# A change to a kernel

A Trainium2 kernel in Tile for eight cores. Each change is traced through the code before it is run; then its result is given, and at the end why.

## The inputs

From the reference program:

~~~python
kernel_name = 'mk_conv_seq_d2_conv_nchw256_8c2a18'
~~~

The reference program's inputs, by name, type and shape, before any split over the cores:

~~~text
x: bfloat16 [4, 256, 56, 56]
L0_conv_w1: bfloat16 [128, 256]
L0_conv_b1: bfloat16 [128]
L0_conv_g1: bfloat16 [128]
L0_conv_be1: bfloat16 [128]
L0_conv_w2: bfloat16 [128, 4, 3, 3]
L0_conv_b2: bfloat16 [128]
L0_conv_g2: bfloat16 [128]
L0_conv_be2: bfloat16 [128]
L0_conv_w3: bfloat16 [32, 256, 4]
L0_conv_b3: bfloat16 [32, 256]
L0_conv_g3: bfloat16 [32, 256]
L0_conv_be3: bfloat16 [32, 256]
L0_conv_g4: bfloat16 [256]
L0_conv_be4: bfloat16 [256]
L1_conv_Wq: bfloat16 [256, 256]
L1_conv_Wk: bfloat16 [256, 256]
L1_conv_Wv: bfloat16 [256, 256]
L1_conv_gamma: bfloat16 [1]
~~~

## The kernel

This version passes the check below.

~~~python
import ml_dtypes
import numpy as np
from concourse import bass, mybir
from concourse.libnrt import (
    PhysicalAddress,
    get_dma_mask_from_physical,
    logical_to_physical_core_id,
)
F32 = mybir.dt.float32
BF = mybir.dt.bfloat16
AF = mybir.ActivationFunctionType
OP = mybir.AluOpType
AX = mybir.AxisListType
ET = mybir.EngineType
GROUPS = [list(range(8))]
NPOS = 12544.0
NCH = 4
CW = 392
OWN = 1568
KEYS = 3136
MT = 25
EPS = 1e-5
ACT_PATHS = 20
SHIFT = 5.75
DEN_MIN = 1e-30
DEN_MAX = 1e36
def input_shard_spec():
    return {"x": (("core_a", "core_b"), None, None, None)}
def _consts():
    k = np.arange(128)
    f = np.zeros((128, 128 + 32 + 8 + 4 + 2 + 9 + 4), np.float32)
    f[:, 0:128] = np.eye(128)
    f[:, 128:160] = k[:, None] // 4 == np.arange(32)[None, :]
    f[:, 160:168] = (k[:, None] // 4) % 8 == np.arange(8)[None, :]
    f[:, 168:172] = k[:, None] % 4 == np.arange(4)[None, :]
    def sel(n, scale):
        i = np.arange(8 * n)
        return (i[:, None] % n == np.arange(n)[None, :]) * np.asarray(scale, np.float32)[None, :]
    f[0:16, 172:174] = sel(2, [-1 / 8, 1 / 8])
    f[0:72, 174:183] = sel(9, [1 / NPOS] * 8 + [-1 / NPOS])
    f[0:32, 183:187] = sel(4, [-1 / 8, 1 / 8, -1 / 8, 1 / 8])
    e = np.zeros((32, 5, 128), np.float32)
    for h in range(4):
        e[np.arange(32), h, 4 * np.arange(32) + h] = 1.0
    e[:, 4, :] = e[:, 0:4, :].sum(1)
    b = np.zeros((128, 128 + 128 + 512 + 640), np.float32)
    b[:, 0:128] = np.eye(128)
    b[:, 128:256] = k[:, None] // 4 == k[None, :] // 4
    for j in range(4):
        b[4 * (k // 4) + j, 256 + 128 * j + k] = 1.0
    b[:32, 768:1408] = e.reshape(32, 640)
    m = np.zeros((2, 128, 2), np.float32)
    m[0, :, 1] = 1.0
    m[1, :, 0] = 1.0
    return f, b.astype(ml_dtypes.bfloat16), m
def _peer_sends(tc, cc, src, dst, sem):
    for arm in tc.SwitchCoreId([ET.Pool], n=128):
        me = arm.pa.phys
        pa = PhysicalAddress.from_phys(me ^ 1)
        cc.remote_dma(
            dst, src, remote_sem=sem, pid=pa.pnc, routing_id=pa.rid,
            dma_engine_mask=get_dma_mask_from_physical(me, me ^ 1),
        )
def kernel(tc, ins, outs):
    nc = tc.nc
    out = outs[0]
    x = ins["x"]
    cf, cb, cm = _consts()
    cf_d = nc.inline_tensor(cf, name="cf32")
    cb_d = nc.inline_tensor(cb, name="cbf16")
    cm_d = nc.inline_tensor(cm, name="cmask")
    half = nc.sync.partition_id() % 2
    with tc.tile_pool(name="main", bufs=1) as P:
        X = P.tile([128, 2, 28, 56], BF, name="X")
        XH = P.tile([128, 2, 2, 56], BF, name="XH")
        w1n = P.tile([128, 256], BF, name="w1n")
        CF = P.tile([128, 187], F32, name="CF")
        CB = P.tile([128, 1408], BF, name="CB")
        CM = P.tile([128, 2], F32, name="CM")
        w2n = P.tile([128, 36], BF, name="w2n")
        nc.scalar.dma_start(out=w1n[:], in_=ins["L0_conv_w1"][:, :])
        nc.scalar.dma_start(out=CB[:, 0:256], in_=cb_d[:, 0:256])
        for s in range(2):
            own = x[:, :, bass.ds(half * 28 + 14 * s, 14), :].rearrange("o (k p) h w -> p (o k) h w", p=128)
            nc.sync.dma_start(out=X[:, :, 14 * s:14 * s + 14, :], in_=own)
        nc.scalar.dma_start(out=CF[:], in_=cf_d[:, :])
        nc.scalar.dma_start(out=w2n[:], in_=ins["L0_conv_w2"][:, :, :, :].rearrange("k i a b -> k (i a b)"))
        for s in range(2):
            row = x[:, :, bass.ds(half * 27 + 28 * s, 1), :].rearrange("o (k p) h w -> p (o k) (h w)", p=128)
            nc.sync.dma_start(out=XH[:, :, s, :], in_=row)
        def vec(name, n, tag):
            t = P.tile([128, n], BF, name=tag + "b")
            nc.sync.dma_start(out=t[:], in_=ins[name][:].rearrange("(k p) -> p k", p=128))
            return t
        def widen(t, tag):
            f = P.tile(list(t.shape), F32, name=tag)
            nc.vector.tensor_copy(out=f[:], in_=t[:])
            return f
        bf = {n: vec("L0_conv_" + n, 1, n) for n in ("g1", "be1")}
        nc.sync.dma_start(out=CM[:], in_=cm_d[bass.ds(half, 1), :, :].rearrange("o p f -> p (o f)"))
        bf.update({n: vec("L0_conv_" + n, 1, n) for n in ("g2", "be2")})
        w3n = P.tile([32, 256, 4], BF, name="w3n")
        nc.scalar.dma_start(out=w3n[:], in_=ins["L0_conv_w3"][:, :, :])
        nc.scalar.dma_start(out=CB[:, 256:1408], in_=cb_d[:, 256:1408])
        g3n = P.tile([32, 2, 256], BF, name="g3n")
        nc.scalar.dma_start(out=g3n[:, 0, :], in_=ins["L0_conv_g3"][:, :])
        nc.scalar.dma_start(out=g3n[:, 1, :], in_=ins["L0_conv_be3"][:, :])
        bf.update({n: vec("L0_conv_" + n, 2, n) for n in ("g4", "be4")})
        Wn = P.tile([128, 3, 2, 256], BF, name="Wn")
        for i, n in enumerate(("L1_conv_Wq", "L1_conv_Wk", "L1_conv_Wv")):
            nc.sync.dma_start(out=Wn[:, i], in_=ins[n][:, :].rearrange("(k p) c -> p k c", p=128))
        gam = P.tile([128, 1], BF, name="gam")
        nc.sync.dma_start(out=gam[:], in_=ins["L1_conv_gamma"][:].unsqueeze(0).broadcast_to([128, 1]))
        idf = CF[:, 0:128]
        mask = CF[:, 128:160]
        mask8 = CF[:, 160:168]
        e4 = CF[:, 168:172]
        SEL = {2: CF[0:16, 172:174], 9: CF[0:72, 174:183], 4: CF[0:32, 183:187]}
        idb = CB[:, 0:128]
        gsum = CB[:, 128:256]
        def pick(j):
            return CB[:, 256 + 128 * j:384 + 128 * j]
        def sel(h):
            return CB[0:32, 768 + h * 128:768 + (h + 1) * 128]
        Y1 = P.tile([128, 30, 58], BF, name="Y1")
        nc.gpsimd.memset(Y1[:, :, 0:58:57], 0.0)
        Y2 = P.tile([128, 13, 128], BF, name="Y2")
        Y2f = Y2[:].rearrange("p a b -> p (a b)")
        nc.gpsimd.memset(Y2[:, 12, :], 0.0)
        ones = P.tile([128, 128], BF, name="ones")
        nc.vector.memset(ones[:], 1.0)
        eps = P.tile([128, 1], F32, name="eps")
        nc.vector.memset(eps[:], EPS)
        nc.scalar.preload_act_table_set("natural_log_exp_and_others")
        def rsqrt(out, in_, scale=1.0):
            nc.scalar.activation(out=out, in_=in_, func=AF.Ln, bias=eps[:], scale=scale)
            nc.scalar.activation(out=out, in_=out, func=AF.Exp, scale=-0.5)
        def all_send(ps, stat, k, tag):
            tp = ps.tile([128, 512], F32, name="ps")
            nc.tensor.transpose(tp[0:k, 0:128], stat, idf)
            snd = P.tile([k, 128], F32, name="snd" + tag)
            rcv = P.tile([8 * k, 128], F32, name="rcv" + tag)
            nc.vector.tensor_copy(out=snd[:], in_=tp[0:k, 0:128])
            with tc.collective(replica_groups=GROUPS, shared_outs=[rcv[:]], sems=1) as cc:
                inc = cc.remote_dma_broadcast_einops(rcv[:], snd[:], remote_sem=cc.sems[0], repeat="R p f -> S (R p) f")
                cc.wait_inc(cc.sems[0], inc, acquire=[rcv[:]])
            return rcv
        def all_sum(ps, rcv, k, tag):
            o = ps.tile([128, 512], F32, name="ps")
            nc.tensor.matmul(o[:, 0:k], lhsT=rcv[:], rhs=SEL[k], start=True, stop=True)
            t = P.tile([128, k], F32, name="tot" + tag)
            nc.vector.tensor_copy(out=t[:], in_=o[:, 0:k])
            return t
        def bn_coeffs(t, g, be, w, tag, meanwhile=None):
            nv = P.tile([128, w], F32, name="nv" + tag)
            a = P.tile([128, w], F32, name="a" + tag)
            d = P.tile([128, w], F32, name="d" + tag)
            for i in range(w):
                nc.vector.scalar_tensor_tensor(out=nv[:, i:i + 1], in0=t[:, 2 * i:2 * i + 1], scalar=t[:, 2 * i:2 * i + 1], in1=t[:, 2 * i + 1:2 * i + 2], op0=OP.mult, op1=OP.subtract)
            rsqrt(a[:], nv[:], -1.0)
            if meanwhile:
                meanwhile()
            nc.vector.tensor_tensor(out=a[:], in0=a[:], in1=g[:], op=OP.mult)
            for i in range(w):
                nc.vector.scalar_tensor_tensor(out=d[:, i:i + 1], in0=a[:, i:i + 1], scalar=t[:, 2 * i:2 * i + 1], in1=be[:, i:i + 1], op0=OP.mult, op1=OP.add)
            return a, d
        def finish_stats(st, tag):
            mv = P.tile([128, 2], F32, name="mv" + tag)
            nc.vector.bn_aggr(out=mv[:], in_=st[:])
            nc.vector.scalar_tensor_tensor(out=mv[:, 1:2], in0=mv[:, 0:1], scalar=mv[:, 0:1], in1=mv[:, 1:2], op0=OP.mult, op1=OP.add)
            return mv
        def local_stats(parts, tag):
            st = P.tile([128, len(parts), 6], F32, name="st" + tag)
            for i, p in enumerate(parts):
                nc.vector.bn_stats(out=st[:, i, :], in_=p)
            return finish_stats(st, tag)
        def affine_relu(eng, out, in_, a, d):
            if eng is nc.scalar:
                nc.scalar.activation(out=out, in_=in_, func=AF.Relu, bias=d, scale=a)
            else:
                nc.vector.tensor_scalar(out=out, in0=in_, scalar1=a, scalar2=d, op0=OP.mult, op1=OP.add)
                nc.vector.tensor_scalar(out=out, in0=out, scalar1=0.0, scalar2=None, op0=OP.max)
        w1T = P.tile([128, 2, 128], BF, name="w1T")
        BD = P.tile([128, 9, 32, 4], BF, name="BD")
        w2T = P.tile([128, 9, 128], BF, name="w2T")
        W3T = P.tile([128, 256], BF, name="W3T")
        GW = P.tile([128, 256], F32, name="GW")
        WW = P.tile([128, 4, 256], BF, name="WW")
        be3T = P.tile([128, 2, 32], F32, name="be3T")
        mu0 = P.tile([128, 2], F32, name="mu0")
        W3E = P.tile([128, 8, 256], BF, name="W3E")
        dT = P.tile([128, 2, 32], F32, name="dT")
        ndT = P.tile([128, 2, 32], F32, name="ndT")
        cst = P.tile([128, 2], F32, name="cst")
        WvT = P.tile([128, 2, 256], F32, name="WvT")
        BT = P.tile([128, 2, 256], BF, name="BT")
        nS = P.tile([128, 1], F32, name="nS")
        with (
            tc.psum_pool(name="psA", bufs=2) as ps,
            tc.psum_pool(name="psP", bufs=1) as psp,
            tc.psum_pool(name="psY", bufs=5) as psy,
            tc.manual_schedule(engines={ET.PE, ET.Activation, ET.DVE}),
        ):
            for t in range(9):
                nc.gpsimd.tensor_tensor(
                    out=BD[:, t], in0=w2n[:].rearrange("p (i t) -> p t i", t=9)[:, t:t + 1, :].broadcast_to([128, 32, 4]),
                    in1=mask.unsqueeze(2).broadcast_to([128, 32, 4]), op=OP.mult)
            tp = ps.tile([128, 1024], BF, name="ps")
            for k in range(2):
                nc.tensor.transpose(tp[:, k * 128:(k + 1) * 128], w1n[:, k * 128:(k + 1) * 128], idb)
            nc.vector.tensor_copy(out=w1T[:], in_=tp[:, 0:256].rearrange("p (a b) -> p a b", a=2))
            y1 = []
            for t in range(4):
                y = psy.tile([128, 512], F32, name="y")
                for k in range(2):
                    nc.tensor.matmul(y[:, 0:CW], lhsT=w1T[:, k, :], rhs=X[:, k, 7 * t:7 * t + 7, :].rearrange("p a b -> p (a b)"), start=(k == 0), stop=(k == 1))
                y1.append(y)
            yh = psy.tile([128, 512], F32, name="y")
            for k in range(2):
                nc.tensor.matmul(yh[:, 0:112], lhsT=w1T[:, k, :], rhs=XH[:, k, :, :].rearrange("p a b -> p (a b)"), start=(k == 0), stop=(k == 1))
            mv1 = local_stats([y[:, 0:CW] for y in y1], "1")
            rcv1 = all_send(ps, mv1[:], 2, "1")
            g1, be1 = widen(bf["g1"], "g1f"), widen(bf["be1"], "be1f")
            for t0, n in ((0, 8), (8, 1)):
                tp = psp.tile([128, 1024], BF, name="pp")
                for t in range(n):
                    nc.tensor.transpose(tp[:, t * 128:(t + 1) * 128], BD[:, t0 + t].rearrange("p a b -> p (a b)"), idb)
                nc.scalar.copy(out=w2T[:, t0:t0 + n, :], in_=tp[:, 0:n * 128].rearrange("p (a b) -> p a b", b=128))
            T1 = all_sum(ps, rcv1, 2, "1")
            w3p = psp.tile([128, 512], F32, name="pp")
            for h in range(4):
                nc.tensor.matmul(w3p[:, 0:256], lhsT=sel(h), rhs=w3n[:, :, h], start=(h == 0), stop=(h == 3))
            nc.tensor.matmul(w3p[:, 256:512], lhsT=sel(4), rhs=g3n[:, 0, :], start=True, stop=True)
            a1, d1 = bn_coeffs(T1, g1, be1, 1, "1", lambda: nc.vector.tensor_copy(out=W3T[:], in_=w3p[:, 0:256]))
            am = P.tile([128, 2], F32, name="am")
            dm = P.tile([128, 2], F32, name="dm")
            nc.gpsimd.tensor_scalar(out=am[:], in0=CM[:], scalar1=a1[:], scalar2=None, op0=OP.mult)
            nc.gpsimd.tensor_scalar(out=dm[:], in0=CM[:], scalar1=d1[:], scalar2=None, op0=OP.mult)
            def halo(s):
                affine_relu(nc.scalar, Y1[:, 29 * s, 1:57], yh[:, 56 * s:56 * s + 56], am[:, s:s + 1], dm[:, s:s + 1])
            for t in range(4):
                affine_relu(nc.vector if t % 2 else nc.scalar, Y1[:, 1 + 7 * t:8 + 7 * t, 1:57], y1[t][:, 0:CW].rearrange("p (a b) -> p a b", b=56), a1[:], d1[:])
                if t % 2 == 0:
                    halo(t // 2)
            nc.vector.tensor_tensor(out=GW[:], in0=w3p[:, 256:512], in1=W3T[:], op=OP.mult)
            zc = []
            st2 = P.tile([128, 4, 6], F32, name="st2")
            for t in range(4):
                z = psy.tile([128, 512], F32, name="y")
                for tap in range(9):
                    ky, kx = tap // 3, tap % 3
                    nc.tensor.matmul(z[:, 0:CW].rearrange("p (a b) -> p a b", b=56), lhsT=w2T[:, tap, :], rhs=Y1[:, 7 * t + ky:7 * t + ky + 7, kx:kx + 56], start=(tap == 0), stop=(tap == 8))
                zc.append(z)
                if t in (0, 1):
                    wj = psp.tile([128, 512], F32, name="pp")
                    for j in range(2):
                        nc.tensor.matmul(wj[:, 256 * j:256 * j + 256], lhsT=pick(2 * t + j), rhs=W3T[:], start=True, stop=True)
                if t == 2:
                    tp = psp.tile([128, 1024], BF, name="pp")
                    for i in range(2):
                        for k in range(2):
                            nc.tensor.transpose(tp[:, (2 * i + k) * 32:(2 * i + k) * 32 + 32], g3n[:, i, k * 128:(k + 1) * 128], idb[0:32, 0:32])
                nc.vector.bn_stats(out=st2[:, t, :], in_=z[:, 0:CW])
                if t in (0, 1):
                    nc.vector.tensor_tensor(out=WW[:, 2 * t:2 * t + 2, :], in0=wj[:].rearrange("p (a b) -> p a b", a=2), in1=W3T[:].unsqueeze(1).broadcast_to([128, 2, 256]), op=OP.mult)
                if t == 2:
                    mu = P.tile([128, 2, 32], F32, name="mu")
                    nc.vector.tensor_copy(out=be3T[:], in_=tp[:, 64:128].rearrange("p (k q) -> p k q", k=2))
                    nc.scalar.activation(out=mu[:], in_=tp[:, 0:64].rearrange("p (k q) -> p k q", k=2), func=AF.Abs, scale=0.8)
                    nc.vector.tensor_tensor(out=mu[:], in0=mu[:], in1=be3T[:], op=OP.add)
                    nc.vector.tensor_reduce(out=mu0[:], in_=mu[:], axis=AX.X, op=OP.add)
            mv2 = finish_stats(st2, "2")
            rcv2 = all_send(ps, mv2[:], 2, "2")
            g2, be2 = widen(bf["g2"], "g2f"), widen(bf["be2"], "be2f")
            g4, be4 = widen(bf["g4"], "g4f"), widen(bf["be4"], "be4f")
            gamf = widen(gam, "gamf")
            g4s = P.tile([128, 2], BF, name="g4s")
            nc.vector.tensor_tensor(out=g4s[:], in0=g4[:], in1=g4[:], op=OP.mult)
            T2 = all_sum(ps, rcv2, 2, "2")
            tp2 = psp.tile([128, 1024], BF, name="pp")
            for k in range(2):
                for m in range(2):
                    nc.tensor.transpose(tp2[:, m * 256 + k * 128:m * 256 + k * 128 + 128], Wn[:, 2, k, m * 128:(m + 1) * 128], idb)
            a2, d2 = bn_coeffs(T2, g2, be2, 1, "2")
            for t in range(4):
                affine_relu(nc.vector if t % 2 else nc.scalar, Y2f[:, CW * t:CW * t + CW], zc[t][:, 0:CW], a2[:], d2[:])
            YT = P.tile([128, 13, 129], BF, name="YT")
            nc.gpsimd.memset(YT[:], 1.0)
            gp = psy.tile([128, 512], F32, name="y")
            def gram(t0, n):
                for t in range(t0, t0 + n):
                    rows = 128 if t < 12 else 32
                    nc.tensor.matmul(gp[:, 0:129], lhsT=YT[0:rows, t, 0:128], rhs=YT[0:rows, t, :], start=(t == 0), stop=(t == 12))
            groups = ((0, 3), (3, 3), (6, 3), (9, 4))
            for i, (t0, n) in enumerate(groups):
                tp = ps.tile([128, 1024], BF, name="ps")
                for t in range(n):
                    nc.tensor.transpose(tp[:, t * 128:t * 128 + 128], Y2[:, t0 + t, :], idb)
                src = tp[:, 0:n * 128].rearrange("p (a b) -> p a b", b=128)
                if i % 2 == 0:
                    nc.scalar.copy(out=YT[:, t0:t0 + n, 0:128], in_=src)
                else:
                    nc.vector.tensor_copy(out=YT[:, t0:t0 + n, 0:128], in_=src)
                if i:
                    gram(*groups[i - 1])
            gram(*groups[-1])
            gm = P.tile([128, 32, 4], F32, name="gm")
            g9 = P.tile([128, 9], F32, name="g9")
            sh = P.tile([128, 1], BF, name="sh")
            nc.scalar.copy(out=sh[:], in_=gp[:, 128:129])
            mr = ps.tile([128, 512], F32, name="ps")
            for j in range(4):
                nc.tensor.matmul(mr[:, j:j + 1], lhsT=pick(j), rhs=sh[:], start=True, stop=True)
            nc.vector.tensor_tensor(out=gm[:], in0=gp[:, 0:128].rearrange("p (g j) -> p g j", j=4), in1=mask.unsqueeze(2).broadcast_to([128, 32, 4]), op=OP.mult)
            nc.vector.tensor_copy(out=g9[:, 8:9], in_=gp[:, 128:129])
            nc.vector.tensor_reduce(out=g9[:, 0:4], in_=gm[:].rearrange("p g j -> p j g"), axis=AX.X, op=OP.add)
            nc.vector.tensor_copy(out=g9[:, 4:8], in_=mr[:, 0:4])
            rcv3 = all_send(ps, g9[:], 9, "3")
            nc.vector.tensor_scalar(out=WvT[:], in0=tp2[:, 0:512].rearrange("p (a b) -> p a b", a=2), scalar1=gamf[:], scalar2=None, op0=OP.mult)
            bp = psp.tile([128, 512], F32, name="pp")
            for k in range(2):
                nc.tensor.matmul(bp[:, 0:256], lhsT=Wn[:, 0, k, 0:128], rhs=Wn[:, 1, k, :], start=(k == 0), stop=(k == 1))
            T9 = all_sum(ps, rcv3, 9, "3")
            for k in range(2):
                nc.tensor.matmul(bp[:, 256:512], lhsT=Wn[:, 0, k, 128:256], rhs=Wn[:, 1, k, :], start=(k == 0), stop=(k == 1))
            C4 = P.tile([128, 4], F32, name="C4")
            nc.vector.scalar_tensor_tensor(out=C4[:], in0=T9[:, 4:8], scalar=T9[:, 8:9], in1=T9[:, 0:4], op0=OP.mult, op1=OP.add)
            CG = P.tile([128, 4, 128], BF, name="CG")
            qm = ps.tile([128, 512], F32, name="ps")
            for j in range(4):
                if j == 1:
                    nc.scalar.activation(out=CG[:, j, :], in_=gsum, func=AF.Copy, scale=C4[:, j:j + 1])
                else:
                    nc.vector.tensor_scalar(out=CG[:, j, :], in0=gsum, scalar1=C4[:, j:j + 1], scalar2=None, op0=OP.mult)
            for n, j in enumerate((0, 2, 1, 3)):
                nc.tensor.matmul(qm[:, 0:256], lhsT=CG[:, j, :], rhs=WW[:, j, :], start=(n == 0), stop=(n == 3))
            MD = P.tile([128, 2, 32], BF, name="MD")
            nc.vector.tensor_scalar(out=MD[:, 0, :], in0=mask, scalar1=T9[:, 8:9], scalar2=None, op0=OP.mult)
            nc.vector.scalar_tensor_tensor(out=MD[:, 1, :], in0=mask, scalar=T9[:, 8:9], in1=MD[:, 0, :], op0=OP.mult, op1=OP.subtract)
            nc.vector.tensor_copy(out=BT[:], in_=bp[:].rearrange("p (a b) -> p a b", a=2))
            R3 = P.tile([128, 256], F32, name="R3")
            A3 = P.tile([128, 256], BF, name="A3")
            rsqrt(R3[:], qm[:, 0:256])
            nc.vector.tensor_tensor(out=A3[:], in0=R3[:], in1=GW[:], op=OP.mult)
            for q in range(8):
                nc.vector.tensor_scalar(out=W3E[:, q, :], in0=A3[:], scalar1=mask8[:, q:q + 1], scalar2=None, op0=OP.mult)
            dp = ps.tile([128, 512], F32, name="ps")
            for k in range(2):
                for i in range(2):
                    nc.tensor.matmul(dp[:, k * 32:k * 32 + 32], lhsT=A3[:, k * 128:(k + 1) * 128], rhs=MD[:, i, :], start=(i == 0), stop=(i == 1))
            nc.vector.tensor_tensor(out=dT[:], in0=be3T[:], in1=dp[:, 0:64].rearrange("p (k q) -> p k q", k=2), op=OP.add)
            nc.vector.tensor_scalar(out=ndT[:], in0=dT[:], scalar1=-1.0, scalar2=None, op0=OP.mult)
        on_act = [(p * ACT_PATHS) // 32 != ((p + 1) * ACT_PATHS) // 32 for p in range(32)]
        nc.vector.tensor_scalar(out=cst[:], in0=mu0[:], scalar1=-0.5, scalar2=None, op0=OP.mult)
        dsel = P.tile([128, 2, 32], F32, name="dsel")
        for p in range(32):
            if on_act[4 * (p % 8) + p // 8]:
                nc.gpsimd.memset(dsel[:, :, p:p + 1], 0.0)
            else:
                nc.gpsimd.tensor_copy(out=dsel[:, :, p:p + 1], in_=dT[:, :, p:p + 1])
        dsum = P.tile([128, 2], F32, name="dsum")
        nc.vector.tensor_reduce(out=dsum[:], in_=dsel[:], axis=AX.X, op=OP.add)
        nc.vector.tensor_tensor(out=cst[:], in0=cst[:], in1=dsum[:], op=OP.add)
        SQ = P.tile([128, 2, 256], BF, name="SQ")
        nc.gpsimd.tensor_tensor(out=SQ[:], in0=BT[:], in1=BT[:], op=OP.mult)
        RC = P.tile([128, NCH, 8, CW], F32, name="RC")
        zt = P.tile([128, CW], F32, name="zt")
        nc.gpsimd.tensor_scalar(out=zt[:], in0=W3E[:, 6:8, :].rearrange("p a b -> p (a b)")[:, 0:CW], scalar1=0.0, scalar2=None, op0=OP.mult)
        for j in range(NCH):
            nc.sync.dma_start(out=RC[:, j], in_=zt[:].unsqueeze(1).broadcast_to([128, 8, CW]))
        V = P.tile([128, 2, OWN], BF, name="V")
        VP = P.tile([128, 2, OWN], BF, name="VP")
        vs = P.tile([128, 2, 2, 2], F32, name="vs")
        with (
            tc.psum_pool(name="psZ", bufs=4) as psz,
            tc.sbuf_pool(name="relu", bufs=6) as RP,
            tc.sbuf_pool(name="accp", bufs=2) as AP_,
        ):
            for cc in range(2):
                for hf in range(2):
                    n0 = hf * 784
                    acc = AP_.tile([128, 784], F32, name="acc")
                    pa = AP_.tile([128, 784], F32, name="pa")
                    da = AP_.tile([128, 784], BF, name="da")
                    prev, na = X[:, cc, 14 * hf:14 * hf + 14, :].rearrange("p a b -> p (a b)"), 0
                    first = {}
                    for i in range(32):
                        p = 8 * (i % 4) + i // 4
                        g = 32 * (p // 8)
                        z = psz.tile([128, 2, 512], F32, name="z")
                        for j in range(2):
                            nc.tensor.matmul(z[:, j, 0:CW], lhsT=W3E[g:g + 32, p % 8, cc * 128:(cc + 1) * 128], rhs=Y2f[g:g + 32, n0 + j * CW:n0 + (j + 1) * CW], start=True, stop=True)
                        if on_act[i]:
                            r = RP.tile([128, 784], BF, name="r")
                            nc.scalar.activation(out=r[:].rearrange("p (a b) -> p a b", a=2), in_=z[:, :, 0:CW], func=AF.Relu, bias=dT[:, cc, p:p + 1], scale=1.0)
                            pool = na % 2 == 0
                            eng, t = (nc.gpsimd, pa) if pool else (nc.vector, da)
                            if pool not in first:
                                first[pool] = r[:]
                            else:
                                eng.tensor_tensor(out=t[:], in0=first[pool], in1=r[:], op=OP.add)
                                first[pool] = t[:]
                            na += 1
                        else:
                            nc.vector.scalar_tensor_tensor(out=acc[:].rearrange("p (a b) -> p a b", a=2), in0=z[:, :, 0:CW], scalar=ndT[:, cc, p:p + 1], in1=prev.rearrange("p (a b) -> p a b", a=2), op0=OP.max, op1=OP.add)
                            prev = acc[:]
                    nc.vector.tensor_tensor(out=acc[:], in0=acc[:], in1=da[:], op=OP.add)
                    vv = V[:, cc, n0:n0 + 784]
                    nc.vector.scalar_tensor_tensor(out=vv, in0=pa[:], scalar=cst[:, cc:cc + 1], in1=acc[:], op0=OP.add, op1=OP.add, accum_out=vs[:, cc, 0, hf:hf + 1])
                    sq = RP.tile([128, 784], BF, name="sq")
                    nc.scalar.activation(out=sq[:], in_=vv, func=AF.Square, accum_out=vs[:, cc, 1, hf:hf + 1])
        VT = P.tile([128, MT, 256], BF, name="VT")
        VX = P.tile([128, 2, 64], BF, name="VX")
        def key_tile(t, k):
            if t < 12:
                return V[:, k, 128 * t:128 * t + 128]
            if t < 24:
                return VP[:, k, 128 * t - 1504:128 * t - 1376]
            return VX[:, k, :]
        a4 = d4 = None
        with tc.collective(replica_groups=GROUPS, shared_outs=[VP[:]], sems=1, alternate_barrier_sems=True) as cc:
            _peer_sends(tc, cc, V[:], VP[:], cc.sems[0])
            cc.wait_inc(cc.sems[0], 16, acquire=[VP[:]])
        X1 = P.tile([128, 2, OWN], BF, name="X1")
        Gq = P.tile([128, 2, OWN], BF, name="Gq")
        Rs = P.tile([128, 2, OWN], F32, name="Rs")
        Wo = P.tile([128, 2, 256], BF, name="Wo")
        with tc.psum_pool(name="psB", bufs=4) as ps:
            mv4 = P.tile([128, 2, 2], F32, name="mv4")
            nc.vector.tensor_reduce(out=mv4[:], in_=vs[:], axis=AX.X, op=OP.add)
            nc.vector.tensor_scalar(out=mv4[:], in0=mv4[:], scalar1=1.0 / OWN, scalar2=None, op0=OP.mult)
            rcv4 = all_send(ps, mv4[:].rearrange("p a b -> p (a b)"), 4, "4")
            sp = ps.tile([128, 512], F32, name="ps")
            for m in range(2):
                for k in range(2):
                    nc.tensor.matmul(sp[:, m:m + 1], lhsT=SQ[:, k, m * 128:(m + 1) * 128], rhs=g4s[:, k:k + 1], start=(k == 0), stop=(k == 1))
            sg = P.tile([128, 2], BF, name="sg")
            nc.vector.tensor_tensor(out=sg[:], in0=g4s[:], in1=sp[:, 0:2], op=OP.mult)
            sp2 = ps.tile([128, 512], F32, name="ps")
            for k in range(2):
                nc.tensor.matmul(sp2[:, 0:1], lhsT=ones[:], rhs=sg[:, k:k + 1], start=(k == 0), stop=(k == 1))
            nc.scalar.activation(out=nS[:], in_=sp2[:, 0:1], func=AF.Ln, bias=eps[:], scale=SHIFT * SHIFT)
            nc.scalar.activation(out=nS[:], in_=nS[:], func=AF.Exp, scale=0.5)
            nc.vector.tensor_scalar(out=nS[:], in0=nS[:], scalar1=-1.0, scalar2=None, op0=OP.mult)
            T4 = all_sum(ps, rcv4, 4, "4")
            a4, d4 = bn_coeffs(T4, g4, be4, 2, "4")
            for k in range(2):
                nc.vector.tensor_copy(out=VX[:, k, 0:32], in_=V[:, k, OWN - 32:])
                nc.vector.tensor_copy(out=VX[:, k, 32:64], in_=VP[:, k, 0:32])
            for t in range(MT):
                tp = ps.tile([128, 1024], BF, name="tp")
                rows = 64 if t == MT - 1 else 128
                for k in range(2):
                    nc.tensor.transpose(tp[0:rows, k * 128:(k + 1) * 128], key_tile(t, k), idb)
                eng = nc.vector if t % 2 else nc.scalar
                (eng.tensor_copy if t % 2 else eng.copy)(out=VT[0:rows, t, :], in_=tp[0:rows, 0:256])
            for k in range(2):
                nc.vector.tensor_scalar(out=X1[:, k, :], in0=V[:, k, :], scalar1=a4[:, k:k + 1], scalar2=d4[:, k:k + 1], op0=OP.mult, op1=OP.add)
                nc.vector.tensor_scalar(out=Wo[:, k, :], in0=WvT[:, k, :], scalar1=a4[:, k:k + 1], scalar2=None, op0=OP.mult)
            cp = ps.tile([128, 512], F32, name="ps")
            for m in range(2):
                for k in range(2):
                    nc.tensor.matmul(cp[:, m:m + 1], lhsT=WvT[:, k, m * 128:(m + 1) * 128], rhs=d4[:, k:k + 1], start=(k == 0), stop=(k == 1))
            co = P.tile([128, 2], F32, name="co")
            nc.vector.tensor_copy(out=co[:], in_=cp[:, 0:2])
            for j in range(NCH):
                for m in range(2):
                    q = ps.tile([128, 512], F32, name="ps")
                    for k in range(2):
                        nc.tensor.matmul(q[:, 0:CW], lhsT=BT[:, k, m * 128:(m + 1) * 128], rhs=X1[:, k, j * CW:(j + 1) * CW], start=(k == 0), stop=(k == 1))
                    nc.scalar.activation(out=Gq[:, m, j * CW:(j + 1) * CW], in_=q[:, 0:CW], func=AF.Copy, scale=a4[:, m:m + 1])
            for k in range(2):
                nc.vector.tensor_scalar(out=Rs[:, k, :], in0=X1[:, k, :], scalar1=co[:, k:k + 1], scalar2=None, op0=OP.add)
        OT = P.tile([128, NCH, 2, CW], BF, name="OT")
        RCb = RC[:].bitcast(BF)
        DR = P.tile([1, NCH, 2], F32, name="DR")
        def normalize(j, U, da, psm, DN, fast):
            c0 = j * CW
            db = DN.tile([128, 2, CW], BF, name="db")
            nc.vector.tensor_scalar(out=db[:], in0=da[:], scalar1=1e-36, scalar2=None, op0=OP.max)
            dn = psm.tile([128, 512], F32, name="mm")
            for i in range(2):
                nc.tensor.matmul(dn[:, 0:CW], lhsT=ones[:], rhs=db[:, i, :], start=(i == 0), stop=(i == 1))
            rd = DN.tile([128, CW], F32, name="rd")
            nc.vector.reciprocal(out=rd[:], in_=dn[:, 0:CW])
            un = DN.tile([128, 2, CW], BF, name="un")
            nc.vector.tensor_tensor(out=un[:], in0=U[:, :, 0:CW], in1=rd[:].unsqueeze(1).broadcast_to([128, 2, CW]), op=OP.mult)
            for m in range(2):
                o = psm.tile([128, 512], F32, name="mm")
                for k in range(2):
                    nc.tensor.matmul(o[:, 0:CW], lhsT=Wo[:, k, m * 128:(m + 1) * 128], rhs=un[:, k, :], start=(k == 0), stop=(k == 1))
                nc.vector.tensor_tensor(out=OT[:, j, m, :], in0=o[:, 0:CW], in1=Rs[:, m, c0:c0 + CW], op=OP.add)
            if fast:
                nc.vector.tensor_reduce(out=DR[:, j, 0:1], in_=dn[0:1, 0:CW], axis=AX.X, op=OP.max)
                nc.vector.tensor_reduce(out=DR[:, j, 1:2], in_=dn[0:1, 0:CW], axis=AX.X, op=OP.min)
        def attend(j, pse, psu, psm, PT, DN, NR=None, row1=None):
            c0 = j * CW
            U = psu.tile([128, 2, 512], F32, name="U")
            da = DN.tile([128, 2, CW], F32, name="da")
            for t2 in range(13):
                e = pse.tile([128, 2, 512], F32, name="e")
                pt = PT.tile([128, 2, CW], BF, name="pt")
                ts = [t for t in (2 * t2, 2 * t2 + 1) if t < MT]
                for i, t in enumerate(ts):
                    n_rows = min(128, KEYS - 128 * t)
                    for k in range(2):
                        nc.tensor.matmul(e[0:n_rows, i, 0:CW], lhsT=key_tile(t, k), rhs=Gq[:, k, c0:c0 + CW], start=(k == 0), stop=(k == 1 and NR is None))
                    if NR is not None:
                        nc.tensor.matmul(e[0:n_rows, i, 0:CW], lhsT=row1[:, 0:n_rows], rhs=NR[:], start=False, stop=True)
                w = len(ts)
                rows = min(128, KEYS - 128 * ts[-1])
                if NR is None:
                    nc.scalar.activation(out=pt[0:rows, 0:w, :], in_=e[0:rows, 0:w, 0:CW], func=AF.Exp, bias=nS[0:rows, :])
                else:
                    nc.scalar.activation(out=pt[0:rows, 0:w, :], in_=e[0:rows, 0:w, 0:CW], func=AF.Exp)
                if t2 == 0:
                    nc.vector.tensor_copy(out=da[:], in_=pt[:])
                else:
                    nc.vector.tensor_tensor(out=da[0:rows, 0:w, :], in0=da[0:rows, 0:w, :], in1=pt[0:rows, 0:w, :], op=OP.add)
                for i, t in enumerate(ts):
                    n_rows = min(128, KEYS - 128 * t)
                    for m in range(2):
                        nc.tensor.matmul(U[:, m, 0:CW], lhsT=VT[0:n_rows, t, m * 128:(m + 1) * 128], rhs=pt[0:n_rows, i, :], start=(t == 0), stop=(t == MT - 1))
            return U, da
        def store(j, r):
            b, hh = r // 2, r % 2
            dst = out[b:b + 1, :, 28 * hh + 7 * j:28 * hh + 7 * j + 7, :].rearrange("o (k p) h w -> p (o k) (h w)", p=128)
            nc.sync.dma_start(out=dst, in_=RCb[:, j, r, :].rearrange("p (a b) -> p a b", a=2))
        with (
            tc.psum_pool(name="psE", bufs=2) as pse,
            tc.psum_pool(name="psU", bufs=1) as psu,
            tc.psum_pool(name="psM", bufs=2) as psm,
            tc.sbuf_pool(name="pt", bufs=4) as PT,
            tc.sbuf_pool(name="dn", bufs=2) as DN,
            tc.collective(replica_groups=GROUPS, shared_outs=[RC[:]], sems=NCH, alternate_barrier_sems=True) as cc,
        ):
            for j in range(NCH):
                U, da = attend(j, pse, psu, psm, PT, DN)
                normalize(j, U, da, psm, DN, True)
                for arm in tc.SwitchCoreId([ET.Pool], n=256):
                    r = arm.logical % 8
                    me = int(arm) % 128
                    to = logical_to_physical_core_id(arm.logical - r, arm.node_id_4, trn_type="TRN2")
                    pa = PhysicalAddress.from_phys(to)
                    cc.remote_dma(
                        RCb[:, j, r, :], OT[:, j].rearrange("p a b -> p (a b)"), remote_sem=cc.sems[j],
                        pid=pa.pnc, routing_id=pa.rid, dma_engine_mask=get_dma_mask_from_physical(me, to))
                    if r == 0:
                        cc.wait_inc(cc.sems[j], 4 * 16 + 4 * 8, acquire=[RC[:, j]])
        for j in range(NCH):
            for r in range(8):
                store(j, r)
        fs = P.tile([1, 8], F32, name="fs")
        fr = P.tile([1, 8, 8], F32, name="fr")
        f2 = P.tile([1, 2], F32, name="f2")
        fi = P.tile([1, 1], mybir.dt.int32, name="fi")
        nc.vector.memset(fs[:], 0.0)
        nc.vector.tensor_reduce(out=f2[:, 0:1], in_=DR[:, :, 0], axis=AX.X, op=OP.max)
        nc.vector.tensor_reduce(out=f2[:, 1:2], in_=DR[:, :, 1], axis=AX.X, op=OP.min)
        nc.vector.tensor_scalar(out=fs[:, 0:1], in0=f2[:, 0:1], scalar1=DEN_MAX, scalar2=None, op0=OP.is_gt)
        nc.vector.tensor_scalar(out=fs[:, 1:2], in0=f2[:, 1:2], scalar1=DEN_MIN, scalar2=None, op0=OP.is_lt)
        with tc.collective(replica_groups=GROUPS, shared_outs=[fr[:]], sems=1) as cc:
            inc = cc.remote_dma_broadcast_einops(fr[:], fs[:], remote_sem=cc.sems[0], repeat="R p f -> S p R f")
            cc.wait_inc(cc.sems[0], inc, acquire=[fr[:]])
        fm = P.tile([1, 1], F32, name="fm")
        nc.vector.tensor_reduce(out=fm[:], in_=fr[:], axis=AX.XY, op=OP.max)
        nc.vector.tensor_copy(out=fi[:], in_=fm[:])
        redo = nc.values_load(fi[0:1, 0:1])
        with tc.If(redo != 0):
            row1 = P.tile([128, 128], BF, name="row1")
            nc.vector.memset(row1[:], 0.0)
            nc.vector.memset(row1[0:1, :], 1.0)
            def keys(k, lo, n):
                parts = []
                if lo < OWN:
                    parts.append((V[:, k, lo:min(lo + n, OWN)], 0))
                if lo + n > OWN:
                    s = max(lo, OWN)
                    parts.append((VP[:, k, s - OWN:lo + n - OWN], s - lo))
                return parts
            with (
                tc.psum_pool(name="psE2", bufs=2) as pse,
                tc.psum_pool(name="psU2", bufs=1) as psu,
                tc.psum_pool(name="psM2", bufs=2) as psm,
                tc.sbuf_pool(name="pt2", bufs=2) as PT,
                tc.sbuf_pool(name="dn2", bufs=1) as DN,
                tc.collective(replica_groups=GROUPS, shared_outs=[RC[:]], sems=NCH) as cc,
            ):
                for j in range(NCH):
                    NR = DN.tile([128, CW], BF, name="NR")
                    nc.gpsimd.memset(NR[:], 0.0)
                    for i in range(4):
                        q0 = j * CW + 98 * i
                        mx = DN.tile([98, 8], F32, name="mx")
                        for m in range(7):
                            e = psm.tile([128, 512], F32, name="mm")
                            for ki, part in [(k, pt) for two in zip(keys(0, 448 * m, 448), keys(1, 448 * m, 448)) for k, pt in enumerate(two)]:
                                src, o = part
                                n = src.shape[-1]
                                nc.tensor.matmul(e[0:98, o:o + n], lhsT=Gq[:, ki, q0:q0 + 98], rhs=src, start=(ki == 0), stop=(ki == 1))
                            nc.vector.tensor_reduce(out=mx[:, m:m + 1], in_=e[0:98, 0:448], axis=AX.X, op=OP.max)
                        nc.vector.tensor_reduce(out=mx[:, 7:8], in_=mx[:, 0:7], axis=AX.X, op=OP.max)
                        tp = psm.tile([128, 512], F32, name="mm")
                        nc.tensor.transpose(tp[0:1, 0:98], mx[:, 7:8], idf[0:98, 0:98])
                        nc.vector.tensor_scalar(out=NR[0:1, 98 * i:98 * i + 98], in0=tp[0:1, 0:98], scalar1=-1.0, scalar2=None, op0=OP.mult)
                    U, da = attend(j, pse, psu, psm, PT, DN, NR, row1)
                    normalize(j, U, da, psm, DN, False)
                    inc = cc.remote_dma_broadcast_einops(
                        RCb[:, j], OT[:, j].rearrange("p a b -> p (a b)"), remote_sem=cc.sems[j], repeat="R p f -> S p R f")
                    cc.wait_inc(cc.sems[j], inc, acquire=[RC[:, j]])
            for j in range(NCH):
                for r in range(8):
                    store(j, r)
~~~

## The check

Each version is built for the chip and then run in the instruction-level simulator with its race detector on. The run must end, and the outputs must be finite and agree with the reference within bounds. A version can fail by a data race, a semaphore race, a deadlock, NaN or inf, wrong values, a read of memory that it has not written, or a refusal by the build. The simulator fills memory that was never written with NaN and refuses most reads of bytes that still belong to an earlier tile. Tile gives a tile its slot at its first write; tiles of one tag take their slots in the order in which the code first writes them, while other ready work may be reordered; a deadlock over slots is found when the kernel is built. The race detector takes semaphore waits and drains, with what follows from them, as order. Queue order serves between TensorE's matmuls and transposes, except in the row-tile case below; on another engine it does not order a compute instruction's write after an earlier compute instruction's read, whatever the distance. It also counts as data races, when nothing orders them, two engines on one PSUM bank and 32-partition quadrant, reads included; two matmuls from different row tiles of one tiling mode into one bank and quadrant; and two Pool instructions in which different Q7 cores both read or both write the same 16 partitions, the cores being counted from each operand's start partition. A wait on an engine's compute instruction covers its earlier compute instructions. Most reads of SBUF or PSUM bytes last written under another tensor's name are refused, padding included.

## Change 1, to the kernel above

~~~diff
--- before.py
+++ after.py
@@ -20,7 +20,10 @@
 KEYS = 3136
 MT = 25
 EPS = 1e-5
-ACT_PATHS = 20
+def _on_act(pg, cb):
+    return pg % 2 == cb % 2 or (pg, cb) in ((0, 3), (4, 1))
+def _cb_order(pg):
+    return (0, 1, 2, 3) if pg % 2 == 0 else (1, 0, 3, 2)
 SHIFT = 5.75
 DEN_MIN = 1e-30
 DEN_MAX = 1e36
@@ -28,7 +31,7 @@
     return {"x": (("core_a", "core_b"), None, None, None)}
 def _consts():
     k = np.arange(128)
-    f = np.zeros((128, 128 + 32 + 8 + 4 + 2 + 9 + 4), np.float32)
+    f = np.zeros((128, 187 + 32), np.float32)
     f[:, 0:128] = np.eye(128)
     f[:, 128:160] = k[:, None] // 4 == np.arange(32)[None, :]
     f[:, 160:168] = (k[:, None] // 4) % 8 == np.arange(8)[None, :]
@@ -39,16 +42,20 @@
     f[0:16, 172:174] = sel(2, [-1 / 8, 1 / 8])
     f[0:72, 174:183] = sel(9, [1 / NPOS] * 8 + [-1 / NPOS])
     f[0:32, 183:187] = sel(4, [-1 / 8, 1 / 8, -1 / 8, 1 / 8])
+    for p in range(32):
+        for cb in range(4):
+            f[32 * cb:32 * cb + 32, 187 + p] = not _on_act(p // 4, cb)
     e = np.zeros((32, 5, 128), np.float32)
     for h in range(4):
         e[np.arange(32), h, 4 * np.arange(32) + h] = 1.0
     e[:, 4, :] = e[:, 0:4, :].sum(1)
-    b = np.zeros((128, 128 + 128 + 512 + 640), np.float32)
+    b = np.zeros((128, 128 + 128 + 512 + 640 + 32), np.float32)
     b[:, 0:128] = np.eye(128)
     b[:, 128:256] = k[:, None] // 4 == k[None, :] // 4
     for j in range(4):
         b[4 * (k // 4) + j, 256 + 128 * j + k] = 1.0
     b[:32, 768:1408] = e.reshape(32, 640)
+    b[:, 1408:1440] = k[:, None] % 32 == np.arange(32)[None, :]
     m = np.zeros((2, 128, 2), np.float32)
     m[0, :, 1] = 1.0
     m[1, :, 0] = 1.0
@@ -74,8 +81,8 @@
         X = P.tile([128, 2, 28, 56], BF, name="X")
         XH = P.tile([128, 2, 2, 56], BF, name="XH")
         w1n = P.tile([128, 256], BF, name="w1n")
-        CF = P.tile([128, 187], F32, name="CF")
-        CB = P.tile([128, 1408], BF, name="CB")
+        CF = P.tile([128, 219], F32, name="CF")
+        CB = P.tile([128, 1440], BF, name="CB")
         CM = P.tile([128, 2], F32, name="CM")
         w2n = P.tile([128, 36], BF, name="w2n")
         nc.scalar.dma_start(out=w1n[:], in_=ins["L0_conv_w1"][:, :])
@@ -101,7 +108,7 @@
         bf.update({n: vec("L0_conv_" + n, 1, n) for n in ("g2", "be2")})
         w3n = P.tile([32, 256, 4], BF, name="w3n")
         nc.scalar.dma_start(out=w3n[:], in_=ins["L0_conv_w3"][:, :, :])
-        nc.scalar.dma_start(out=CB[:, 256:1408], in_=cb_d[:, 256:1408])
+        nc.scalar.dma_start(out=CB[:, 256:1440], in_=cb_d[:, 256:1440])
         g3n = P.tile([32, 2, 256], BF, name="g3n")
         nc.scalar.dma_start(out=g3n[:, 0, :], in_=ins["L0_conv_g3"][:, :])
         nc.scalar.dma_start(out=g3n[:, 1, :], in_=ins["L0_conv_be3"][:, :])
@@ -116,6 +123,8 @@
         mask8 = CF[:, 160:168]
         e4 = CF[:, 168:172]
         SEL = {2: CF[0:16, 172:174], 9: CF[0:72, 174:183], 4: CF[0:32, 183:187]}
+        dmask = CF[:, 187:219]
+        fold = CB[:, 1408:1440]
         idb = CB[:, 0:128]
         gsum = CB[:, 128:256]
         def pick(j):
@@ -188,9 +197,12 @@
         WW = P.tile([128, 4, 256], BF, name="WW")
         be3T = P.tile([128, 2, 32], F32, name="be3T")
         mu0 = P.tile([128, 2], F32, name="mu0")
-        W3E = P.tile([128, 8, 256], BF, name="W3E")
+        WZ = P.tile([128, 4, 8, 128], F32, name="WZ")
+        nc.vector.memset(WZ[:], 0.0)
+        WZb = WZ[:].bitcast(BF)
         dT = P.tile([128, 2, 32], F32, name="dT")
-        ndT = P.tile([128, 2, 32], F32, name="ndT")
+        dZ = P.tile([128, 2, 4, 8], F32, name="dZ")
+        ndZ = P.tile([128, 2, 4, 8], F32, name="ndZ")
         cst = P.tile([128, 2], F32, name="cst")
         WvT = P.tile([128, 2, 256], F32, name="WvT")
         BT = P.tile([128, 2, 256], BF, name="BT")
@@ -343,72 +355,114 @@
             rsqrt(R3[:], qm[:, 0:256])
             nc.vector.tensor_tensor(out=A3[:], in0=R3[:], in1=GW[:], op=OP.mult)
             for q in range(8):
-                nc.vector.tensor_scalar(out=W3E[:, q, :], in0=A3[:], scalar1=mask8[:, q:q + 1], scalar2=None, op0=OP.mult)
+                o, i, m = WZb[0:32, 0, q, 0:128], A3[0:32, 0:128], mask8[0:32, q:q + 1]
+                if q < 4:
+                    nc.vector.tensor_scalar(out=o, in0=i, scalar1=m, scalar2=None, op0=OP.mult)
+                else:
+                    nc.scalar.activation(out=o, in_=i, func=AF.Copy, scale=m)
             dp = ps.tile([128, 512], F32, name="ps")
             for k in range(2):
                 for i in range(2):
                     nc.tensor.matmul(dp[:, k * 32:k * 32 + 32], lhsT=A3[:, k * 128:(k + 1) * 128], rhs=MD[:, i, :], start=(i == 0), stop=(i == 1))
             nc.vector.tensor_tensor(out=dT[:], in0=be3T[:], in1=dp[:, 0:64].rearrange("p (k q) -> p k q", k=2), op=OP.add)
-            nc.vector.tensor_scalar(out=ndT[:], in0=dT[:], scalar1=-1.0, scalar2=None, op0=OP.mult)
-        on_act = [(p * ACT_PATHS) // 32 != ((p + 1) * ACT_PATHS) // 32 for p in range(32)]
-        nc.vector.tensor_scalar(out=cst[:], in0=mu0[:], scalar1=-0.5, scalar2=None, op0=OP.mult)
-        dsel = P.tile([128, 2, 32], F32, name="dsel")
-        for p in range(32):
-            if on_act[4 * (p % 8) + p // 8]:
-                nc.gpsimd.memset(dsel[:, :, p:p + 1], 0.0)
-            else:
-                nc.gpsimd.tensor_copy(out=dsel[:, :, p:p + 1], in_=dT[:, :, p:p + 1])
-        dsum = P.tile([128, 2], F32, name="dsum")
-        nc.vector.tensor_reduce(out=dsum[:], in_=dsel[:], axis=AX.X, op=OP.add)
-        nc.vector.tensor_tensor(out=cst[:], in0=cst[:], in1=dsum[:], op=OP.add)
+            for h in range(4):
+                for cb in range(4):
+                    o = dZ[32 * h:32 * h + 32, :, cb, :]
+                    i = dT[32 * cb:32 * cb + 32].rearrange("p k (g h) -> p k g h", h=4)[:, :, :, h]
+                    if cb % 2:
+                        nc.vector.tensor_copy(out=o, in_=i)
+                    else:
+                        nc.scalar.copy(out=o, in_=i)
+            nc.vector.tensor_scalar(out=ndZ[:], in0=dZ[:], scalar1=-1.0, scalar2=None, op0=OP.mult)
+            for cc in range(2):
+                for g in range(4):
+                    if (cc, g) != (0, 0):
+                        nc.gpsimd.tensor_tensor(
+                            out=WZb[32 * g:32 * g + 32, g, :, 128 * cc:128 * cc + 128], in0=A3[32 * g:32 * g + 32, 128 * cc:128 * cc + 128].unsqueeze(1).broadcast_to([32, 8, 128]),
+                            in1=mask8[32 * g:32 * g + 32, :].unsqueeze(2).broadcast_to([32, 8, 128]), op=OP.mult)
+            dsel = P.tile([128, 2, 32], F32, name="dsel")
+            nc.gpsimd.tensor_tensor(out=dsel[:], in0=dT[:], in1=dmask.unsqueeze(1).broadcast_to([128, 2, 32]), op=OP.mult)
         SQ = P.tile([128, 2, 256], BF, name="SQ")
         nc.gpsimd.tensor_tensor(out=SQ[:], in0=BT[:], in1=BT[:], op=OP.mult)
         RC = P.tile([128, NCH, 8, CW], F32, name="RC")
         zt = P.tile([128, CW], F32, name="zt")
-        nc.gpsimd.tensor_scalar(out=zt[:], in0=W3E[:, 6:8, :].rearrange("p a b -> p (a b)")[:, 0:CW], scalar1=0.0, scalar2=None, op0=OP.mult)
+        nc.gpsimd.tensor_scalar(out=zt[:], in0=WZb[:, 3, 6:8, :].rearrange("p a b -> p (a b)")[:, 0:CW], scalar1=0.0, scalar2=None, op0=OP.mult)
         for j in range(NCH):
             nc.sync.dma_start(out=RC[:, j], in_=zt[:].unsqueeze(1).broadcast_to([128, 8, CW]))
         V = P.tile([128, 2, OWN], BF, name="V")
         VP = P.tile([128, 2, OWN], BF, name="VP")
         vs = P.tile([128, 2, 2, 2], F32, name="vs")
+        units = [(hf, cc, pg, cb) for hf in range(2) for cc in range(2) for pg in range(8) for cb in _cb_order(pg)]
         with (
-            tc.psum_pool(name="psZ", bufs=4) as psz,
-            tc.sbuf_pool(name="relu", bufs=6) as RP,
-            tc.sbuf_pool(name="accp", bufs=2) as AP_,
+            tc.psum_pool(name="psZ", bufs=3) as psz,
+            tc.psum_pool(name="psS", bufs=1) as pss,
+            tc.sbuf_pool(name="relu", bufs=12) as RP,
+            tc.sbuf_pool(name="accp", bufs=5) as AP_,
+            tc.manual_schedule(engines={ET.PE, ET.Activation, ET.DVE}),
         ):
-            for cc in range(2):
-                for hf in range(2):
-                    n0 = hf * 784
-                    acc = AP_.tile([128, 784], F32, name="acc")
-                    pa = AP_.tile([128, 784], F32, name="pa")
-                    da = AP_.tile([128, 784], BF, name="da")
-                    prev, na = X[:, cc, 14 * hf:14 * hf + 14, :].rearrange("p a b -> p (a b)"), 0
-                    first = {}
-                    for i in range(32):
-                        p = 8 * (i % 4) + i // 4
-                        g = 32 * (p // 8)
-                        z = psz.tile([128, 2, 512], F32, name="z")
-                        for j in range(2):
-                            nc.tensor.matmul(z[:, j, 0:CW], lhsT=W3E[g:g + 32, p % 8, cc * 128:(cc + 1) * 128], rhs=Y2f[g:g + 32, n0 + j * CW:n0 + (j + 1) * CW], start=True, stop=True)
-                        if on_act[i]:
-                            r = RP.tile([128, 784], BF, name="r")
-                            nc.scalar.activation(out=r[:].rearrange("p (a b) -> p a b", a=2), in_=z[:, :, 0:CW], func=AF.Relu, bias=dT[:, cc, p:p + 1], scale=1.0)
-                            pool = na % 2 == 0
-                            eng, t = (nc.gpsimd, pa) if pool else (nc.vector, da)
-                            if pool not in first:
-                                first[pool] = r[:]
-                            else:
-                                eng.tensor_tensor(out=t[:], in0=first[pool], in1=r[:], op=OP.add)
-                                first[pool] = t[:]
-                            na += 1
-                        else:
-                            nc.vector.scalar_tensor_tensor(out=acc[:].rearrange("p (a b) -> p a b", a=2), in0=z[:, :, 0:CW], scalar=ndT[:, cc, p:p + 1], in1=prev.rearrange("p (a b) -> p a b", a=2), op0=OP.max, op1=OP.add)
-                            prev = acc[:]
-                    nc.vector.tensor_tensor(out=acc[:], in0=acc[:], in1=da[:], op=OP.add)
-                    vv = V[:, cc, n0:n0 + 784]
-                    nc.vector.scalar_tensor_tensor(out=vv, in0=pa[:], scalar=cst[:, cc:cc + 1], in1=acc[:], op0=OP.add, op1=OP.add, accum_out=vs[:, cc, 0, hf:hf + 1])
-                    sq = RP.tile([128, 784], BF, name="sq")
-                    nc.scalar.activation(out=sq[:], in_=vv, func=AF.Square, accum_out=vs[:, cc, 1, hf:hf + 1])
+            saccs, chain, todo, left, closing = {}, {}, [], {}, []
+            def two(ap):
+                return ap.rearrange("p (a b) -> p a b", a=2)
+            def sums(limit):
+                batch = [t for t in todo if t[0] <= limit]
+                batch = [t for t in batch if t[1] == batch[0][1]][:4] if batch else []
+                for t in batch:
+                    todo.remove(t)
+                for j in range(2):
+                    for _, q, cb, r in batch:
+                        if q not in saccs:
+                            saccs[q] = pss.tile([128, 2, 512], F32, name="sacc")
+                            for c in range(4):
+                                left[q, c, 0] = left[q, c, 1] = 0
+                        nc.tensor.matmul(saccs[q][32 * cb:32 * cb + 32, j, 0:CW], lhsT=fold, rhs=r[:, j * CW:(j + 1) * CW], start=(left[q, cb, j] == 0), stop=(left[q, cb, j] == total[cb] - 1), tile_position=(0, 32 * cb))
+                        left[q, cb, j] += 1
+            total = {cb: sum(_on_act(pg, cb) for pg in range(8)) + 1 - (cb % 2 == 0) for cb in range(4)}
+            def close(q):
+                hf, cc = q
+                vv = V[:, cc, 784 * hf:784 * hf + 784]
+                xin = X[:, cc, 14 * hf:14 * hf + 14, :].rearrange("p a b -> p (a b)")
+                nc.vector.scalar_tensor_tensor(out=two(vv), in0=saccs[q][:, :, 0:CW], scalar=cst[:, cc:cc + 1], in1=two(xin), op0=OP.add, op1=OP.add, accum_out=vs[:, cc, 0, hf:hf + 1])
+                sq = RP.tile([128, 784], BF, name="r")
+                nc.scalar.activation(out=sq[:], in_=vv, func=AF.Square, accum_out=vs[:, cc, 1, hf:hf + 1])
+            for u, (hf, cc, pg, cb) in enumerate(units):
+                q = (hf, cc)
+                z = psz.tile([128, 2, 512], F32, name="z")
+                for j in range(2):
+                    for h in range(4):
+                        p = 4 * pg + h
+                        nc.tensor.matmul(z[32 * h:32 * h + 32, j, 0:CW], lhsT=WZb[:, p // 8, p % 8, 128 * cc + 32 * cb:128 * cc + 32 * cb + 32], rhs=Y2f[:, 784 * hf + j * CW:784 * hf + (j + 1) * CW], start=True, stop=True, tile_position=(0, 32 * h))
+                if _on_act(pg, cb):
+                    r = RP.tile([128, 784], BF, name="r")
+                    nc.scalar.activation(out=two(r[:]), in_=z[:, :, 0:CW], func=AF.Relu, bias=dZ[:, cc, cb, pg:pg + 1], scale=1.0)
+                    if cb % 2 == 0 and pg == 0:
+                        chain[q, cb] = r
+                    else:
+                        todo.append((u, q, cb, r))
+                else:
+                    last = not any(not _on_act(g, cb) for g in range(pg + 1, 8))
+                    prev = chain.get((q, cb))
+                    acc = RP.tile([128, 784], BF, name="r") if last else prev if prev is not None and prev.dtype == F32 else AP_.tile([128, 784], F32, name="acc")
+                    nd = ndZ[:, cc, cb, pg:pg + 1]
+                    if prev is not None:
+                        nc.vector.scalar_tensor_tensor(out=two(acc[:]), in0=z[:, :, 0:CW], scalar=nd, in1=two(prev[:]), op0=OP.max, op1=OP.add)
+                    else:
+                        nc.vector.tensor_scalar(out=two(acc[:]), in0=z[:, :, 0:CW], scalar1=nd, scalar2=None, op0=OP.max)
+                    chain[q, cb] = acc
+                    if last:
+                        todo.append((u, q, cb, acc))
+                if u == 8:
+                    dsum = P.tile([128, 2], F32, name="dsum")
+                    nc.vector.tensor_reduce(out=dsum[:], in_=dsel[:], axis=AX.X, op=OP.add)
+                    nc.vector.scalar_tensor_tensor(out=cst[:], in0=mu0[:], scalar=-0.5, in1=dsum[:], op0=OP.mult, op1=OP.add)
+                if len([t for t in todo if t[0] <= u - 3]) >= 4 or (todo and todo[0][1] != q and todo[0][0] <= u - 3):
+                    sums(u - 3)
+                    for q2 in list(saccs):
+                        if q2 not in closing and all(left[q2, c, 1] == total[c] for c in range(4)):
+                            closing.append(q2)
+                            close(q2)
+            while todo:
+                sums(len(units))
+            close((1, 1))
         VT = P.tile([128, MT, 256], BF, name="VT")
         VX = P.tile([128, 2, 64], BF, name="VX")
         def key_tile(t, k):
~~~

### Trace

1. The diff, in order.
   - `ACT_PATHS` gives way to `_on_act(pg, cb)` and `_cb_order`.
   - CF grows to 219 columns (`dmask`) and CB to 1440 (`fold`).
   - W3E becomes WZ, [128,4,8,128] F32, with a bf16 view WZb, [128,4,8,256], cleared by DVE.
   - dZ and ndZ replace ndT.
   - WZb is filled by DVE and ACT (cc 0, g 0) and by seven Pool products at start partitions 0, 32, 64 and 96. dsel becomes one Pool product.
   - `zt` now reads WZb.
   - The psum pools are psZ (3 bufs) and psS (1); relu has 12 slots under one tag "r", and accp has 5.
   - The path loop becomes 128 units with column-tiled matmuls, `sums` and `close`, in manual order.

2. Constants. `f` has 187+32 = 219 columns and CF matches. `b` has 1408+32 = 1440, and the second DMA now covers `256:1440`. `dmask` and `fold` are therefore written before use.

3. Algebra. With p = 4pg+h, row 32h+c of z holds channel 128cc+32cb+c. `dZ[32h.., :, cb, :]` takes `dT[32cb.., k, 4g+h]`, and both sides have shape [32,2,8]. `fold` is k%32==c, so it sums the four h rows into `sacc[32*cb+c]`. dmask holds `not _on_act(p // 4, cb)` on rows 32cb. X enters in `close` and -0.5·mu0 enters through `cst`. The identity max(z,-d)+d = relu(z+d) holds, so the values agree up to bf16 rounding of the chain sums.

4. Weights. Is an unwritten part of WZ multiplied? `nc.vector.memset(WZ[:], 0.0)` writes all 16384 bytes per partition. Block g then receives A3·mask8 only on rows 32g to 32g+31. The other rows give 0·Y2, and Y2 is finite. The memset and the view are one tensor.

5. Counts. On-act groups: cb 0 and cb 2 have pg 0, 2, 4, 6; cb 1 has 1, 3, 5, 7 and 4; cb 3 has 1, 3, 5, 7 and 0. Totals are 4, 6, 4, 6. For cb 0 the todo receives pg 2, 4, 6 plus the final chain, four in all. For cb 1 it receives five plus the chain, six. `start` and `stop` match these counts.

6. Slots of "r". Todo units of one q are 3,4,6,8,10,12,14,16,17,18,20,22,24..31. `sums` runs at u = 11 (3,4,6,8), 19 (10,12,14,16), 25 (17,18,20,22) and 30 (24 to 27). For the first q it runs again at 32 (28,29), 33 (30) and 34 (31), and `close` follows at 34. The live count stays below 12. Every release precedes the reuse in program order, so the manual order makes no cycle. At most four chains use the five acc slots. The next sacc is first written at u = 43, after `close` at 34. The tail `while todo` ends with `close((1, 1))`.

7. PSUM. z and sacc take two banks each: 3·2 + 2 = 8. In z, four matmuls at `(0, 32 * h)` write separate quadrants from one row tile. `start=True` clears the bits of the written bank and quadrants only, as the Trainium skill's PSUM page states. In sacc each cb has its own quadrant and each j its own bank, so open groups do not clear each other.

8. SBUF in bytes, rounded to 32 per tile. Inputs and constants from X to gam: 17504. Y1, Y2, ones, eps: 24608. Widened vectors, sends, receives, totals, coefficients and stats: 29632. w1T to mu0: 38624. WZ: 55008. dT to nS: 58912. am to dsum: 66240. SQ, RC, zt: 119008. V, VP, vs: 131584. VT to Wo: 170752. The rest, with OT and row1: 177792. relu is 12·1568 = 18816 and accp is 5·3136 = 15680. The sum is 212288, against 208 KiB = 212992. It fits with 704 bytes to spare, if nothing unseen is reserved.

9. Operand rules. `close` and the chain op have one PSUM input and one SBUF input. The quadrant moves into dZ have a single input. Each Pool product has both inputs and its output at 32g, all in SBUF. `close` first runs at u = 34, after `cst` is set at u = 8.

10. Pool against Pool. Before the change every Pool operand spanning partitions began at 0, so core k always served 16k to 16k+15. The new products begin at `32 * g`. With cores counted from the start partition, a product at g = 1 has core 0 on 32 to 47 and core 1 on 48 to 63. At g = 3 core 0 is on 96 to 111. The next instruction, `nc.gpsimd.tensor_tensor(out=dsel[:], in0=dT[:], in1=dmask...)`, spans 128 partitions, so core 2 reads and writes 32 to 47. Does anything order them?

11. dsel needs dT (DVE) and CF only. dT follows the A3 matmuls and does not wait on the Pool products. dsel neither reads nor writes WZ, so no data dependency draws a wait. The Trainium skill's GPSIMD page says consecutive Pool instructions are no barrier between cores. Core 2 takes no part in the g products, so it may start dsel while core 0 is still serving 32 to 47. Both write, and both read, the same 16 partitions from different cores, which the detector counts.

12. Does another placement remove it? SQ is also a 128-partition Pool op and depends only on BT. Placed before the products it leaves core 2 on 32 to 47 while core 0 enters g = 1; placed after, it repeats step 11. `zt` reads WZb and so has a data dependency on the g = 3 products; that order would protect only what follows `zt`. Pool is not in the manual engine set, so `zt` could be scheduled before dsel, yet it cannot separate SQ and dsel from the products on every order. No printed line separates dsel or SQ from them.

13. Weighing. Values, counts, slots, banks and bytes close; the byte margin is thin. The unclosed place is the Pool products at 32, 64 and 96 beside dsel and SQ. Whether the builder adds a Pool wait without a data dependency is not shown. The forecast is a data race between Pool cores, met before the path loop's results matter.

Verdict before the run: it fails with a data race (chance of passing: 36 in 100).

### Result

The version passed the check.

## Why change 1 passed

A near version was refused by the build:

~~~text
ValueError: Not enough space for pool "accp" with 18.375 kb per partition, max_allocated=0 in MemoryType.SB. There was 15.84375 kb per partition left
Pool allocated at kernel.py:458
~~~

From that version to this one (the hunks that bear on the fault; one other is left out):

~~~diff
--- before.py
+++ after.py
@@ -398,5 +398,5 @@
             tc.psum_pool(name="psS", bufs=1) as pss,
             tc.sbuf_pool(name="relu", bufs=12) as RP,
-            tc.sbuf_pool(name="accp", bufs=6) as AP_,
+            tc.sbuf_pool(name="accp", bufs=5) as AP_,
             tc.manual_schedule(engines={ET.PE, ET.Activation, ET.DVE}),
         ):
@@ -414,8 +414,7 @@
                             saccs[q] = pss.tile([128, 2, 512], F32, name="sacc")
                             for c in range(4):
-                                left[q, c] = 0
-                        nc.tensor.matmul(saccs[q][32 * cb:32 * cb + 32, j, 0:CW], lhsT=fold, rhs=r[:, j * CW:(j + 1) * CW], start=(left[q, cb] == 0), stop=(left[q, cb] == total[cb] - 1), tile_position=(0, 32 * cb))
-                        if j == 1:
-                            left[q, cb] += 1
+                                left[q, c, 0] = left[q, c, 1] = 0
+                        nc.tensor.matmul(saccs[q][32 * cb:32 * cb + 32, j, 0:CW], lhsT=fold, rhs=r[:, j * CW:(j + 1) * CW], start=(left[q, cb, j] == 0), stop=(left[q, cb, j] == total[cb] - 1), tile_position=(0, 32 * cb))
+                        left[q, cb, j] += 1
             total = {cb: sum(_on_act(pg, cb) for pg in range(8)) + 1 - (cb % 2 == 0) for cb in range(4)}
             def close(q):
@@ -442,8 +441,9 @@
                 else:
                     last = not any(not _on_act(g, cb) for g in range(pg + 1, 8))
-                    acc = RP.tile([128, 784], BF, name="r") if last else AP_.tile([128, 784], F32, name="acc")
+                    prev = chain.get((q, cb))
+                    acc = RP.tile([128, 784], BF, name="r") if last else prev if prev is not None and prev.dtype == F32 else AP_.tile([128, 784], F32, name="acc")
                     nd = ndZ[:, cc, cb, pg:pg + 1]
-                    if (q, cb) in chain:
-                        nc.vector.scalar_tensor_tensor(out=two(acc[:]), in0=z[:, :, 0:CW], scalar=nd, in1=two(chain[q, cb][:]), op0=OP.max, op1=OP.add)
+                    if prev is not None:
+                        nc.vector.scalar_tensor_tensor(out=two(acc[:]), in0=z[:, :, 0:CW], scalar=nd, in1=two(prev[:]), op0=OP.max, op1=OP.add)
                     else:
                         nc.vector.tensor_scalar(out=two(acc[:]), in0=z[:, :, 0:CW], scalar1=nd, scalar2=None, op0=OP.max)
~~~

The tightest place is SBUF at pool "accp". One acc tile is 784·4 = 3136 bytes. The near version's `bufs=6` asks 18816 bytes, the message's 18.375 kb, against 15.84375 kb (16224 bytes) left. `bufs=5` asks 15680 bytes and fits with 544 to spare. The rule, that a pool must fit what is left, comes from the message.

`prev if prev is not None and prev.dtype == F32` updates a chain in place. Each half and channel block then holds four F32 tiles at most, one per `cb`. In the near version every non-last step took a new tile, and where the chain already had a tile, the old one was still being read. How that would fare with five slots is not run.

The same edit closes a value fault that the refusal hid (not run). The first batch, units 3, 4, 6 and 8, holds `cb` 3 twice. With `left[q, cb]` raised only at `j == 1`, both `j == 0` matmuls would carry `start=True`. By the Trainium skill's PSUM page the second overwrites the first, losing a path group. `left[q, cb, j] += 1` gives one start per bank and quadrant.

The Pool products at `32 * g` ran beside `dsel` and `SQ` without a report.

The trace in hindsight. Step 11 went wrong, and steps 12 and 13 rest on it: "Core 2 takes no part in the g products, so it may start dsel while core 0 is still serving 32 to 47." It took the absence of a data dependency in the source as the absence of order, although the semaphores are generated by the builder and are not printed. The products read `A3` and `mask8` and write `WZb`; `dsel` reads `dT` and `dmask` (other columns of CF) and writes `dsel`; `SQ` uses only `BT`. No byte is shared, but the check's rule names partitions, not bytes, so that alone does not clear the pair. The check counts such a pair as a race when nothing orders it, so the pass shows that the pair was ordered, by semaphores that are not printed.

Step 8's margin of 704 bytes should be 544: its sum of the printed tiles is right, but 160 bytes more were not available, and the run does not show what holds them; the verdict of a fit held. Step 5 called the start flags right without noting that the first batch repeats a `cb`. Step 6's counts of todo units and batches are right.

To carry over. When partial sums are batched over two banks, check that the start flag is counted per bank as well as per quadrant, and add the pool in bytes. For Pool operands moved to a new start partition, compare the partitions that each core serves, ask what orders the two instructions, and do not take unprinted semaphores as missing.
